# A change to a kernel

A Trainium2 kernel in raw Bass. Each change is traced through the code before it is run; then its result is given, and at the end why.

## The inputs

From the reference program:

~~~python
kernel_name = 'mk_macaron_d1_jaxref_r8_90f061'
~~~

The reference program's inputs, by name, type and shape:

~~~text
L0_attn_x: float32 [8, 1024, 128]
L0_attn_W_in: float32 [128, 772]
L0_attn_conv_w: float32 [512, 4]
L0_attn_conv_b: float32 [512]
L0_attn_dt_bias: float32 [4]
L0_attn_A_log: float32 [4]
L0_attn_D: float32 [4]
L0_attn_norm_w: float32 [256]
L0_attn_W_out: float32 [256, 128]
L0_ffn_router_w: float32 [8, 128]
L0_ffn_w_gate: float32 [8, 128, 256]
L0_ffn_w_up: float32 [8, 128, 256]
L0_ffn_w_down: float32 [8, 256, 128]
~~~

## The kernel

This version passes the check below. Parts that the changes do not touch are left out, as marked.

~~~python
import concourse.bass as bass
from concourse import mybir
from contextlib import ExitStack
P = 128
D = 128
BATCH, SEQ = 8, 1024
N = BATCH * SEQ
TILES = N // P
E = 8
H = 256
WROW = 4 * H + 4 * D
DOWN = 4 * H
LN_EPS = 1e-5
INNER = 2 * D
HEADS, HD = 4, 64
STATE = 128
# ... lines 17 to 20 left out
CT = SEQ // P
# ... lines 22 to 34 left out
        self.index, self.first, self.tiles, self.pair = index, first, tiles, pair
# ... lines 36 to 52 left out
class Chain:
    def __init__(self, eng, sem, base=0):
        self.eng, self.sem, self.base, self.n = eng, sem, base, 0
    def __call__(self, ins):
        ins.then_inc(self.sem, 1)
        self.n += 1
        self.eng.wait_ge(self.sem, self.base + self.n)
def bc(ap, shape):
    return ap.broadcast_to(shape)
# ... lines 62 to 64 left out
def build(nc, io, out):
    ctx = ExitStack()
    with ctx:
        def sb(name, shape, dt=fp32):
            return ctx.enter_context(nc.sbuf_tensor(name, shape, dt))
        def sem(name):
            return ctx.enter_context(nc.semaphore(name))
# ... lines 72 to 82 left out
        upto = sb("upto", [P, P])
        after = sb("after", [P, P])
# ... lines 85 to 102 left out
        xd_dram = [nc.dram_tensor(f"x_dispatched{h}", ((2 * (n + SPARE) - 1) * P, D), fp32, kind="Internal").ap()
                   for h, n in enumerate(X_HOMES)]
        yd_dram = [nc.dram_tensor(f"y_dispatched{h}", ((2 * (n + SPARE) - 1) * P, D), fp32, kind="Internal").ap()
                   for h, n in enumerate(Y_HOMES)]
# ... lines 107 to 112 left out
        class Norms:
# ... lines 114 to 128 left out
            def factors(self, dve, chain, b):
# ... lines 130 to 137 left out
                nc.vector.scalar_tensor_tensor(out=self.shift[:], in0=self.mv[:, :, 0], scalar=-1.0, in1=self.rstd[:],
                                               op0=ALU.mult, op1=ALU.mult).then_inc(self.s_factors, 1)
# ... lines 140 to 146 left out
            def plus(self, act, b, h, more=None, shift=None):
                more = self.more[:] if more is None else more
# ... lines 149 to 155 left out
        class MixerWeights:
# ... lines 157 to 178 left out
            def dve(self, dve, step):
# ... lines 180 to 186 left out
                else:
                    for k in range(2):
                        c(nc.vector.tensor_scalar(w_out[:, k, :], w_out[:, k, :], self.norm_w[:, k:k + 1], None, ALU.mult))
# ... lines 190 to 193 left out
            def dve_end(self, dve):
                dve.wait_ge(self.s_a, 1)
                self.c(nc.vector.tensor_scalar(neg_a[:], neg_a[:], -1.0, None, ALU.mult))
        class Setup:
            FILLS = [(0, 0, 15), (1, 0, 31), (2, 0, 31), (0, 15, 39), (1, 31, 47), (3, 0, 55), (2, 31, 39)]
            def __init__(self):
# ... lines 200 to 207 stand in the diff
                self.s_fill = [sem(f"filled{n}") for n in range(len(self.FILLS))]
            def load_x(self, sp, b):
                sp.dma_start(x_sb[:, CT * b:CT * b + CT, :],
# ... lines 211 to 220 stand in the diff
                at = first * P
                for n, r in (((end - first) // 4 * 4, 4), ((end - first) % 4, (end - first) % 4)):
                    if n:
                        to = xd_dram[home][at:at + n * P, :].rearrange("(j p r) d -> p j (r d)", p=P, r=r)
                        eng.dma_start(to, bc(zeros[:, 0:r * D].unsqueeze(1), list(to.shape))).then_inc(self.s_fill[part], 16)
                        at += n * P
            def wait_filled(self, eng, part):
# ... lines 228 to 234 stand in the diff
                nc.scalar.activation(down[:, :, 0, :], down[:, :, 1, :].bitcast(fp32), ACT.Copy).then_inc(self.s_high, 1)
            def low(self, dve, e):
                dve.wait_ge(self.s_high, e + 1)
                w = w_res[:, e, :]
                down = w[:, DOWN:].rearrange("p (c k d) -> p c k d", c=2, k=2)
                nc.vector.tensor_tensor(w[:, 2 * H:4 * H], w[:, 2 * H:4 * H].bitcast(fp32), w[:, 0:2 * H].bitcast(fp32),
                                        ALU.subtract)
                nc.vector.tensor_tensor(down[:, :, 1, :], down[:, :, 1, :].bitcast(fp32), down[:, :, 0, :].bitcast(fp32),
                                        ALU.subtract).then_inc(self.s_split, 1)
            def store(self, sp, e):
# ... lines 245 to 251 stand in the diff
                nc.gpsimd.memset(ident[:], 0.0)
                c(nc.gpsimd.memset(earlier8[:], 1.0))
                up = dict(pattern=[[1, P]], base=0, channel_multiplier=-1, fill=0.0)
                down = dict(pattern=[[-1, P]], base=0, channel_multiplier=1)
                nc.gpsimd.affine_select(out=ident[:], in_=ident[:], compare_op=ALU.not_equal, fill=1.0, **down)
                nc.gpsimd.affine_select(out=before_bf[:], in_=ones_bf[:], compare_op=ALU.is_gt, **up)
                nc.gpsimd.affine_select(out=upto[:], in_=ones[:], compare_op=ALU.is_ge, **up)
                nc.gpsimd.affine_select(out=after[:], in_=ones[:], compare_op=ALU.is_gt, fill=0.0, **down)
                nc.gpsimd.affine_select(out=earlier8[:], in_=earlier8[:], compare_op=ALU.is_gt,
                                        pattern=[[1, E], [-1, E]], base=0, channel_multiplier=0, fill=0.0)
                for to, pattern, base in ((rank8, [[-1, E]], E), (thresh, [[P, MOST]], 0),
                                          (tile_no, [[1, 2 * (MOST + SPARE)]], 0)):
                    last = nc.gpsimd.iota(to[:], pattern=pattern, base=base, channel_multiplier=0,
# ... lines 265 to 270 stand in the diff
        class Combine:
            s_back = [sem(f"rows_back{i}") for i in range(4)]
            s_one = sem("first_added")
            s_both = sem("both_added")
            def __init__(self, tb, layer, groups):
                self.shift = TILES * layer
                self.rows = [yd_dram[g.y_home][0:(2 * g.pairs - 1) * P, :] for g in groups for _ in range(g.tiles)]
                self.y_in = [[tb(f"y_in{i}{k}", [P, D]) for k in range(2)] for i in range(4)]
# ... lines 279 to 290 left out
            def dve(self, dve, t):
# ... lines 292 to 294 left out
                nc.vector.scalar_tensor_tensor(out=x_sb[:, t, :], in0=y[0][:], scalar=gate[:, 0, t:t + 1],
                                               in1=x_sb[:, t, :], op0=ALU.mult, op1=ALU.add).then_inc(self.s_one, 1)
                dve.wait_ge(self.s_one, n + 1)
                nc.vector.scalar_tensor_tensor(out=x_sb[:, t, :], in0=y[1][:], scalar=gate[:, 1, t:t + 1],
                                               in1=x_sb[:, t, :], op0=ALU.mult, op1=ALU.add).then_inc(self.s_both, 1)
        class Router:
# ... lines 301 to 351 left out
            def factors(self, dve, c, first, n):
# ... lines 353 to 355 left out
                nc.vector.scalar_tensor_tensor(out=self.shift[:, 0:n], in0=self.mv[:, 0:n, 0], scalar=-1.0,
                                               in1=self.rstd[:, 0:n], op0=ALU.mult, op1=ALU.mult).then_inc(self.s_ms, 1)
            def norm(self, act, k, part, first):
                act.wait_ge(self.s_ms, part + 1)
                self.normed(act, k, first, self.rstd[:], self.shift[:])
            def normed(self, act, k, first, rstd, shift):
                for t in (2 * k, 2 * k + 1):
                    j = t - first
                    last = nc.scalar.activation(xn_sb[:, t, :], x_sb[:, t, :], ACT.Identity,
                                                bias=shift[:, j:j + 1], scale=rstd[:, j:j + 1])
                last.then_inc(self.s_xn, 1)
# ... lines 367 to 372 left out
            def xT_copy(self, act, k, ps):
                need(act, self.s_lg, k - 3)
                act.wait_ge(self.s_tr, k + 1)
                nc.scalar.activation(self.xT[k % 4][:], ps, ACT.Copy).then_inc(self.s_xT, 1)
# ... lines 377 to 403 left out
            def select(self, dve, c, g):
# ... lines 405 to 410 left out
                nc.vector.tensor_copy(self.tsum[:], self.base[:]).then_inc(self.s_ts, 1)
# ... lines 412 to 422 left out
            def bases(self, dve, c, g, ps, ps_total):
                n = g.tiles
                full = [P, n, E]
                at = self.at[:, 0:n, :]
# ... lines 427 to 439 left out
            def rows(self, dve, c, g):
                n = g.tiles
                tiles = slice(g.first, g.end)
                work, work2, at = self.work[:, 0:n, :], self.work2[:, 0:n], self.at[:, 0:n, :]
# ... lines 444 to 485 left out
        class Experts:
            def __init__(self, tag, tb, groups, router, two_banks):
# ... lines 488 to 505 left out
                self.s_sg = sem(f"{tag}_silu")
# ... lines 507 to 517 left out
            def rows(self, home, i):
                at = 2 * (i - self.group[i].pair) * P
                return home[at:at + self.live(i) * P, :].rearrange("(j p) d -> p j d", p=P)
            def load(self, sp, i):
# ... lines 522 to 524 left out
                sp.dma_start(self.xr[i % XB][:, 0:self.live(i), :], self.rows(xd_dram[self.group[i].x_home], i)).then_inc(self.s_xr[i % XB], 16)
            def store(self, sp, i):
                sp.wait_ge(self.s_y, i + 1)
                need(sp, self.s_yo[i % 2], 16 * (i // 2))
                sp.dma_start(self.rows(yd_dram[self.group[i].y_home], i), self.yr[i % 2][:, 0:self.live(i), :]).then_inc(self.s_yo[i % 2], 16)
# ... lines 530 to 576 left out
            def down(self, pe, i):
                pe.wait_ge(self.s_hl, i + 1)
                self.out_bank_free(pe, i)
                for u in range(self.live(i)):
                    w = self.weights(i, u)
                    to = self.out_bank(i)[:, u * 2 * D:(u + 1) * 2 * D]
                    for c in range(2):
                        at = DOWN + c * 2 * D
# ... lines 585 to 587 left out
            def silu(self, act, i):
# ... lines 589 to 591 left out
                nc.scalar.activation(self.sg[i % 2][:, 0:n, :], b_gu[i % 2][:].rearrange("p (u f) -> p u f", u=2)[:, 0:n, 0:H],
                                     ACT.Silu).then_inc(self.s_sg, 1)
# ... lines 594 to 599 left out
            def x_high(self, act, i):
# ... lines 601 to 603 left out
                nc.scalar.activation(self.xh[i % 3][:, 0:n], b_x[:, 0:n], ACT.Copy).then_inc(self.s_xh, 1)
            def out_low(self, act, i):
# ... lines 606 to 608 left out
                nc.scalar.activation(self.yl[i % 2][:, 0:n, :], both[:, 0:n, 1, :], ACT.Copy).then_inc(self.s_ylow, 1)
            def hidden(self, dve, i):
                dve.wait_ge(self.s_sg, i + 1)
# ... lines 612 to 616 left out
            def hidden_low(self, dve, i):
# ... lines 618 to 620 left out
                nc.vector.tensor_tensor(self.hl[i % 2][:, 0:n, :], b_h[:, 0:n * P].rearrange("p (u f) -> p u f", f=P),
                                        self.hh[i % 2][:, 0:n, :].bitcast(fp32), ALU.subtract).then_inc(self.s_hl, 1)
# ... lines 623 to 668 left out
        def mixer(tmp, r, s_w2, setup):
            def tb(name, shape, dt=fp32):
                return tmp.enter_context(nc.sbuf_tensor(name, shape, dt))
            combine = Combine(tb, 0, LAYER1)
            xTb = [tb("xT_high", [D, 4 + SEQ], f32r), tb("xT_low", [D, 4 + SEQ], f32r)]
# ... lines 674 to 676 left out
            dt = [tb(f"dt{s}", [P, CT, HEADS]) for s in range(2)]
            da = [tb(f"da{s}", [P, CT, HEADS]) for s in range(2)]
            e1 = tb("softplus_e", [P, CT, HEADS])
            e2 = tb("softplus_s", [P, CT, HEADS])
# ... lines 681 to 690 stand in the diff
            state = tb("state", [STATE, HEADS, HD])
            y = [tb(f"y{i}", [P, HEADS, HD]) for i in range(2)]
            junk = tb("squares", [P, INNER])
            junk2 = tb("squares2", [P, D])
            yT = tb("yT", [P, INNER])
            ob = [tb(f"out_rows{s}", [P, CT, D]) for s in range(2)]
            ssq = [tb(f"ssq{s}", [P, CT]) for s in range(2)]
            ssq2 = [tb(f"ssq2{s}", [P, CT]) for s in range(2)]
            tn = tb("newton", [P, 3 * CT])
            var3 = tb("factor_var", [P, 3 * CT])
            rstd3 = tb("factor_rstd", [P, 3 * CT])
            mv2 = tb("factor_moments", [P, 2 * CT, 2])
            shift2 = tb("factor_shift", [P, 2 * CT])
            rstd_one = tb("factor_rstd_and_one", [P, CT])
            stmp = tb("state_decayed", [STATE, HEADS, HD])
            b_acc, b_z, b_seg, b_g, b_tok, b_y, b_up = banks[0:2], banks[2], banks[3], banks[4], banks[5], banks[6], banks[7]
# ... lines 707 to 712 left out
            s_zc = sem("m_z_copied")
            s_si = sem("m_silu")
            s_sz = sem("m_silu_z")
# ... lines 716 to 731 stand in the diff
            s_yd = sem("m_y_read")
            s_y = sem("m_y")
            s_yt = sem("m_y_turned")
# ... lines 735 to 739 left out
            s_zz = sem("m_pad")
            s_fac = sem("m_factors")
            B = BATCH
# ... lines 743 to 747 left out
            STATS, MOMENTS, NORM, TURN, LOGITS, CHOOSE, COUNTS = (6, 7), 9, 10, 11, 13, 14, 15
            LAST_OF = {g.end // CT - 1: g for g in LAYER2}
            GROUP_OF = [g for g in LAYER2 for _ in range(g.tiles // CT)]
            KS = CT // 2
            SEND = [CT * g.end // CT + COUNTS + 1 for g in LAYER2[0:2]]
# ... lines 753 to 755 left out
            def since(t, b, stage):
                return t - (CT * (b + 1) + stage)
            def sends(t):
                for g in LAYER2[0:2]:
                    at = g.first + 2 * (t - SEND[g.index])
                    if g.first <= at < g.end:
                        return range(at, at + 2)
                return range(0)
            AHEAD = 2 * CT + 6
            with nc.Block() as block:
                @block.gpsimd
# ... lines 767 to 772 stand in the diff
                            pool.wait_ge(s_y, t - 1)
                        nc.gpsimd.tensor_tensor(xsd[t % 2][:], tok[t % 2][:, 0:INNER].rearrange("p (h d) -> p h d", d=HD),
                                                bc(d_skip[:].unsqueeze(2), [P, HEADS, HD]), ALU.mult).then_inc(s_xd, 1)
# ... lines 776 to 779 left out
                    for t in range(TILES):
                        if t + 1 < TILES:
                            skip(t + 1)
                        if t + AHEAD + 2 < TILES:
                            combine.pool(pool, t + AHEAD + 2)
                        if t == SEND[0]:
                            setup.wait_filled(pool, 5)
                        for n in sends(t):
                            r.scatter(pool, GROUP_OF[n // CT], n)
                @block.sync
# ... lines 790 to 795 stand in the diff
                        for e in range(E // 2 * half, E // 2 * (half + 1)):
                            sp.dma_start(w_res[:, e, :].bitcast(fp32), w_dram[e * P:(e + 1) * P, :]).then_inc(s_w2, 16)
                @block.tensor
                def _(pe):
# ... lines 800 to 807 left out
                    def conv(b, g, first_tap=0, last_tap=CONV_K - 1):
# ... lines 809 to 815 left out
                        for tap in range(first_tap, last_tap + 1):
                            at = 1 + tap + 512 * h
                            for i, (w, x) in enumerate(((0, 0), (0, 1), (1, 0))):
                                last = pe.matmul(acc[:], wc[w][:, tap, k * P:(k + 1) * P], xTb[x][:, at:at + 512],
# ... lines 820 to 822 left out
                    def zdt(b, c):
                        n = CT * b + c
                        pe.wait_ge(s_xl, 2 * b + 2)
                        z_bank_free(pe)
                        at = 4 + P * c
                        for i, (x, w) in enumerate(((0, 0), (0, 1), (1, 0))):
# ... lines 829 to 840 stand in the diff
                            pe.wait_ge(*g_read[0])
                    def front(t):
                        b, c = divmod(t, CT)
                        cols = slice(c * P, (c + 1) * P)
                        cs = cT[b % 2]
# ... lines 846 to 848 left out
                        pe.wait_ge(s_da, b + 1)
                        for j, k in enumerate((0, 1, 2)):
                            last = pe.transpose(b_tok[:, j * P:(j + 1) * P], cs[k][:, cols], ident[:])
                        if c == 0:
                            every = da[b % 2][:].rearrange("p c h -> p (c h)")
                            at, n = INNER + STATE, CT * HEADS
                            pe.matmul(b_tok[:, at:at + n], upto[:], every, start=True, stop=True)
                            last = pe.matmul(b_tok[:, at + n:at + 2 * n], ones[:], every, start=True, stop=True)
# ... lines 857 to 866 stand in the diff
                        if t >= 1:
                            pe.wait_ge(s_yd, t)
                            pe.wait_ge(s_st, t)
                            if 2 <= t <= FREE:
                                pe.wait_ge(s_yc, t - 1)
                        if c:
                            pe.matmul(b_y[:, INNER:], cT[b % 2][3][:, c * P:(c + 1) * P],
# ... lines 874 to 880 stand in the diff
                    def turn_y(t):
                        pe.wait_ge(s_y, t + 1)
                        if t < FREE:
                            pe.wait_ge(s_st, t + 1)
                        else:
                            pe.wait_ge(s_ce, 8 * B)
# ... lines 887 to 891 left out
                    def project(t):
                        pe.wait_ge(s_yc, t + 1)
                        z_bank_free(pe)
                        for k in range(2):
                            last = pe.matmul(b_z[:, 0:D], yT[:, k * P:(k + 1) * P], w_out[:, k, :],
                                             start=(k == 0), stop=(k == 1))
                        last.then_inc(s_o, 1)
                        used[1] += 1
                    pe.wait_ge(s_zz, 2)
                    turn(0)
                    for g in range(8):
                        conv(0, g)
                        zdt(0, g)
# ... lines 905 to 910 stand in the diff
                        b, c = divmod(t, CT)
                        more = b + 1 < B
                        if t + 1 < TILES:
                            front(t + 1)
                        if c == 5 and b + 2 < B:
                            turn(b + 2)
                        convs = [(b + ahead, g) for ahead, g in CONVS[c] if b + ahead < B and (ahead, g) != EARLY]
# ... lines 918 to 923 left out
                        if more and c < ZSTEPS:
# ... lines 925 to 927 left out
                        if t >= 1:
                            project(t - 1)
                        if t <= FREE:
# ... lines 931 to 936 stand in the diff
                            h = since(t, q, TURN)
                            if h in (0, 1):
                                g_bank_free(pe)
                                for n in range(2):
                                    r.turn(pe, KS * q + 2 * h + n, b_g[:, n * 2 * P:(n + 1) * 2 * P], 4)
                                g_read[0] = (r.s_xT, KS * q + 2 * h + 2)
                            if since(t, q, LOGITS) == 0:
                                g_bank_free(pe)
                                for n in range(KS):
                                    r.logits(pe, KS * q + n, b_g[:, n * 2 * E:(n + 1) * 2 * E], q)
                                g_read[0] = (r.s_lread, q + 1)
# ... lines 948 to 954 left out
                def _(act):
                    def x_high(b):
                        for h in range(2):
# ... lines 958 to 961 left out
                            nc.scalar.activation(xTb[0][:, 4 + 512 * h:516 + 512 * h], b_acc[h][:], ACT.Copy).then_inc(s_xh, 1)
# ... lines 963 to 970 left out
                    def z_copy(b, c):
                        act.wait_ge(s_z, CT * b + c + 1)
                        nc.scalar.activation(zr[b % 2][:, c, :], b_z[:, 0:ZW], ACT.Copy).then_inc(s_zc, 1)
                    def silus(b):
# ... lines 975 to 978 left out
                            last = nc.scalar.activation(cT[b % 2][k][:], cT[b % 2][k][:], ACT.Silu)
                        last.then_inc(s_si, 1)
                        nc.scalar.activation(zr[b % 2][:, :, 0:INNER], zr[b % 2][:, :, 0:INNER], ACT.Silu).then_inc(s_sz, 1)
# ... lines 982 to 995 stand in the diff
                        act.wait_ge(s_tk, t + 1)
                        if t >= 2:
                            act.wait_ge(s_mid, t - 1)
                            act.wait_ge(s_xd, t - 1)
                        n = INNER + STATE
                        nc.scalar.activation(tok[i][:, 0:n], b_tok[:, 0:n], ACT.Copy).then_inc(s_tc, 1)
                        if c == 0:
                            if b >= 2:
                                act.wait_ge(s_y, CT * (b - 1))
                            nc.scalar.activation(exs[b % 2][:].rearrange("p k c h -> p (k c h)"),
                                                 b_tok[:, n:n + 2 * CT * HEADS], ACT.Exp)
                        act.wait_ge(s_sg, t + 1)
                        nc.scalar.activation(seg[i][:].rearrange("p h i -> p (h i)"), b_seg[:], ACT.Exp).then_inc(s_eg, 1)
                    def y_copy(t):
# ... lines 1010 to 1012 left out
                        nc.scalar.activation(yT[:], turned_y(t), ACT.Copy).then_inc(s_yc, 1)
# ... lines 1014 to 1033 left out
                        if g in (4, 5):
                            act.wait_ge(norms.s_factors, 2)
                            norms.act(act, 1, g - 4)
# ... lines 1037 to 1044 stand in the diff
                    for h in range(2):
                        norms.plus(act, 1, h)
                    conv_copy(1, 2)
                    for t in range(TILES):
                        b, c = divmod(t, CT)
# ... lines 1050 to 1057 stand in the diff
                            y_copy(t - 1)
                        if more and c < ZSTEPS:
                            z_copy(b + 1, 2 * c)
                        for ahead, g in CONVS[c]:
                            if b + ahead < B:
# ... lines 1063 to 1065 left out
                        if more and c < ZSTEPS:
                            z_copy(b + 1, 2 * c + 1)
                        for q in range(ROUTED):
                            h = since(t, q, TURN)
                            if h in (0, 1):
# ... lines 1071 to 1082 stand in the diff
                        if b + 2 < B and c in (6, 7):
                            norms.plus(act, b + 2, c - 6, rstd_one[:], shift2[:, 0:CT])
                        if more and c == 5:
                            silus(b + 1)
                    y_copy(TILES - 1)
                    out_copy(TILES - 1)
                @block.vector
                def _(dve):
                    ch = Chain(dve, norms.s_chain, norms.chained)
                    rc = Chain(dve, r.s_ch)
# ... lines 1093 to 1097 left out
                    def x_low(b):
                        for h in range(2):
                            dve.wait_ge(s_xh, 2 * b + h + 1)
                            cols = slice(4 + 512 * h, 516 + 512 * h)
                            nc.vector.tensor_tensor(xTb[1][:, cols], b_acc[h][:], xTb[0][:, cols].bitcast(fp32),
                                                    ALU.subtract).then_inc(s_xl, 1)
# ... lines 1104 to 1110 left out
                    def dt_end(b):
                        d = dt[b % 2]
                        dve.wait_ge(s_d1, b + 1)
                        ch(nc.vector.tensor_scalar(e3[:], e2[:], 2.0, None, ALU.add))
                        ch(nc.vector.reciprocal(e3[:], e3[:]))
                        ch(nc.vector.tensor_tensor(e2[:], e2[:], e3[:], ALU.mult))
                        ch(nc.vector.tensor_tensor(e1[:], e2[:], e2[:], ALU.mult))
                        ch(nc.vector.tensor_scalar(e3[:], e1[:], 2.0 / 15, None, ALU.mult))
                        for n in (13, 11, 9, 7, 5, 3):
                            ch(nc.vector.scalar_tensor_tensor(out=e3[:], in0=e3[:], scalar=2.0 / n, in1=e1[:], op0=ALU.add, op1=ALU.mult))
                        ch(nc.vector.scalar_tensor_tensor(out=e3[:], in0=e3[:], scalar=2.0, in1=e2[:], op0=ALU.add, op1=ALU.mult))
                        ch(nc.vector.scalar_tensor_tensor(out=d[:], in0=d[:], scalar=0.0, in1=e3[:], op0=ALU.max, op1=ALU.add))
# ... lines 1123 to 1147 stand in the diff
                        hd = [P, HEADS, HD]
                        up = b_up[:, 0:INNER].rearrange("p (h d) -> p h d", d=HD)
                        yd, yo = (b_y[:, n * INNER:(n + 1) * INNER].rearrange("p (h d) -> p h d", d=HD) for n in range(2))
                        if c:
                            ch(nc.vector.tensor_tensor(stmp[:], state[:], bc(exs[b % 2][:, 1, c, :].unsqueeze(2), hd), ALU.mult))
                        dve.wait_ge(s_mid, t + 1)
                        if c:
                            nc.vector.tensor_tensor(state[:], stmp[:], up, ALU.add).then_inc(s_st, 1)
# ... lines 1156 to 1161 left out
                        if c:
                            ch(nc.vector.tensor_tensor(y[i][:], yo, bc(exs[b % 2][:, 0, c, :].unsqueeze(2), hd), ALU.mult))
                            ch(nc.vector.tensor_tensor(y[i][:], y[i][:], xsd[i][:], ALU.add))
                            nc.vector.tensor_tensor(y[i][:], y[i][:], yd, ALU.add).then_inc(s_yd, 1)
                        else:
                            nc.vector.tensor_tensor(y[i][:], xsd[i][:], yd, ALU.add).then_inc(s_yd, 1)
                        dve.wait_ge(s_yd, t + 1)
                        dve.wait_ge(s_sz, b + 1)
                        nc.vector.tensor_tensor(y[i][:], y[i][:], zr[b % 2][:, c, 0:INNER].rearrange("p (h d) -> p h d", d=HD),
                                                ALU.mult).then_inc(s_y, 1)
                        dve.wait_ge(s_st, t + 1)
                    def factors(b):
# ... lines 1174 to 1188 left out
                        if 2 <= b < B:
                            dve.wait_ge(r.s_xn, KS * (b - 2))
# ... lines 1191 to 1198 left out
                        if b < B:
                            nc.vector.scalar_tensor_tensor(out=shift2[:, 0:high - CT], in0=mv2[:, 0:high - CT, 0], scalar=-1.0,
                                                           in1=rstd3[:, CT:high], op0=ALU.mult, op1=ALU.mult).then_inc(s_fac, 1)
                    def finish_rows(b):
                        dve.wait_ge(norms.s_plus, 2 * b + 2)
                        for c in range(CT):
                            last = nc.vector.scalar_tensor_tensor(out=x_sb[:, CT * b + c, :], in0=ob[b % 2][:, c, :],
                                                                  scalar=rstd3[:, c:c + 1], in1=x_sb[:, CT * b + c, :],
                                                                  op0=ALU.mult, op1=ALU.add)
# ... lines 1208 to 1212 left out
                    norms.factors(dve, ch, 1)
                    for t in range(2 * CT, AHEAD):
                        residual(t)
# ... lines 1216 to 1221 stand in the diff
                        if b + 1 < B and c == 4:
                            dt_raw(b + 1)
                        if t + 1 < TILES:
                            mix(t + 1)
                        if b + 2 < B and c == 5:
                            x_low(b + 2)
                        after_mid(t)
                        if t + AHEAD < TILES:
                            residual(t + AHEAD)
                        if c == 1:
# ... lines 1232 to 1239 stand in the diff
                                    at = CT * q + 4 * n
                                    r.stats(dve, rc, range(at, at + 4), CT * q)
                            if since(t, q, LOGITS) == 0:
                                r.take(dve, CT * q, CT, GROUP_OF[q].first, b_g[:, 0:CT * E], q)
                            if since(t, q, CHOOSE) == 0 and q in LAST_OF:
# ... lines 1245 to 1247 left out
                            if since(t, q, COUNTS) == 0 and q in LAST_OF:
# ... lines 1249 to 1255 left out
        R_LG, R_TOT = 2 * P, 2 * P + MOST * E
        b_rx = b_r[:, 0:2 * P]
        def logits_at(g, k):
            at = R_LG + (2 * k - g.first) * E
            return b_r[:, at:at + 2 * E]
        def counts_at(g, bank=b_r):
            return bank[:, 0:g.tiles * E], bank[:, R_TOT:R_TOT + E]
        class Beside:
# ... lines 1264 to 1287 left out
            def dve(self, dve, c, i):
                if i == self.chosen:
                    n = self.g.end - self.part_first
                    at = (self.part_first - self.g.first) * E
# ... lines 1292 to 1302 left out
        def first_stage(tmp, mixer_weights, setup):
            def tb(name, shape, dt=fp32):
                return tmp.enter_context(nc.sbuf_tensor(f"f1_{name}", shape, dt))
# ... lines 1306 to 1323 left out
            with nc.Block() as block:
                @block.sync
                def _(sp):
                    setup.load_x(sp, 0)
                    sp.dma_start(rw_sb[:], io["router_wT"]).then_inc(setup.s_rw, 16)
# ... lines 1329 to 1340 left out
                    sp.wait_ge(setup.s_wst, 16 * E)
                    ex.wait_stored(sp, PAIRS1)
                @block.gpsimd
                def _(pool):
                    setup.pool(pool)
                    for g in LAYER1:
                        setup.wait_filled(pool, g.index)
# ... lines 1348 to 1355 left out
                def _(pe):
                    pe.wait_ge(setup.s_const, 1)
                    pe.wait_ge(setup.s_rw, 16)
# ... lines 1359 to 1365 left out
                    for i in range(-4, PAIRS1 + 2):
                        if i == 0:
                            pe.wait_ge(setup.s_split, E)
# ... lines 1369 to 1404 left out
                def _(dve):
                    c = Chain(dve, r.s_ch)
                    ln_chain = Chain(dve, norms.s_chain)
                    def loaded(g):
                        for b in range(g.first // CT, (g.end + CT - 1) // CT):
                            dve.wait_ge(setup.s_x[b], 16)
# ... lines 1411 to 1423 left out
                    dve.wait_ge(setup.s_const, 1)
# ... lines 1425 to 1432 left out
                    for i in range(-4, PAIRS1 + 2):
                        ex.dve_step(dve, i)
                        for s in beside:
# ... lines 1436 to 1439 left out
                            if s.start > 0 and n in (0, 1):
                                at = s.g.first + n * s.g.tiles // 2
# ... lines 1442 to 1460 left out
        def last_stage(tmp, r, s_w2, setup):
# ... lines 1462 to 1480 left out
            with nc.Block() as block:
# ... lines 1482 to 1494 left out
                def _(pool):
                    setup.wait_filled(pool, 6)
# ... lines 1497 to 1541 left out
        setup = Setup()
# ... lines 1543 to 1552 left out
def kernel(**inputs):
# ... lines 1554 to 1563 left out
    arrays, io = {}, {}
    for name in _INS:
        a = np.ascontiguousarray(given[name])
        arrays[f"in_{name}_dram"] = a
        io[name] = nc.dram_tensor(f"in_{name}_dram", a.shape, mybir.dt.from_np(a.dtype), kind="ExternalInput").ap()
# ... lines 1569 to 1572 left out
~~~

## The check

Each version is built for the chip and then run in the instruction-level simulator with its race detector on. The run must end, and the outputs must be finite and agree with the reference within bounds. A version can fail by a data race, a semaphore race, a deadlock, NaN or inf, wrong values, a read of memory that it has not written, or a refusal by the build. The simulator fills memory that was never written with NaN and refuses most reads of bytes that still belong to an earlier tile.

## Change 1, to the kernel above

~~~diff
--- before.py
+++ after.py
@@ -200,8 +200,9 @@
                 self.s_x = [sem(f"x_loaded{b}") for b in range(BATCH)]
                 self.s_rw = sem("router_loaded")
                 self.s_const = sem("constants_made")
+                self.s_made = sem("constants_chain")
                 self.s_zero = sem("zeros_made")
-                self.s_raw = [sem(f"raw_loaded{e}") for e in range(E)]
+                self.s_raw = [sem(f"raw_loaded{n}") for n in range(E // 2)]
                 self.s_high = sem("weights_high")
                 self.s_split = sem("weights_split")
                 self.s_wst = sem("weights_stored")
@@ -211,10 +212,10 @@
                              io["x"][b * SEQ:(b + 1) * SEQ, :].rearrange("(t p) d -> p t d", p=P)).then_inc(self.s_x[b], 16)
             def load_raw(self, sp, e):
                 raw = w_res[:, e, :].bitcast(fp32)
-                sp.dma_start(raw[:, 2 * H:3 * H], io["w_gate"][e]).then_inc(self.s_raw[e], 16)
-                sp.dma_start(raw[:, 3 * H:4 * H], io["w_up"][e]).then_inc(self.s_raw[e], 16)
+                sp.dma_start(raw[:, 2 * H:3 * H], io["w_gate"][e]).then_inc(self.s_raw[e // 2], 16)
+                sp.dma_start(raw[:, 3 * H:4 * H], io["w_up"][e]).then_inc(self.s_raw[e // 2], 16)
                 sp.dma_start(raw[:, DOWN:].rearrange("p (c k d) -> p c k d", c=2, k=2)[:, :, 1, :],
-                             io["w_down"][e].rearrange("(c p) d -> p c d", p=P)).then_inc(self.s_raw[e], 16)
+                             io["w_down"][e].rearrange("(c p) d -> p c d", p=P)).then_inc(self.s_raw[e // 2], 16)
             def fill(self, eng, part):
                 home, first, end = self.FILLS[part]
                 eng.wait_ge(self.s_zero, 1)
@@ -228,7 +229,7 @@
                 _, first, end = self.FILLS[part]
                 eng.wait_ge(self.s_fill[part], 16 * (((end - first) // 4 > 0) + ((end - first) % 4 > 0)))
             def high(self, act, e):
-                act.wait_ge(self.s_raw[e], 48)
+                act.wait_ge(self.s_raw[e // 2], 96)
                 w = w_res[:, e, :]
                 nc.scalar.activation(w[:, 0:2 * H], w[:, 2 * H:4 * H].bitcast(fp32), ACT.Copy)
                 down = w[:, DOWN:].rearrange("p (c k d) -> p c k d", c=2, k=2)
@@ -245,7 +246,7 @@
                 sp.wait_ge(self.s_split, e + 1)
                 sp.dma_start(w_dram[e * P:(e + 1) * P, :], w_res[:, e, :].bitcast(fp32)).then_inc(self.s_wst, 16)
             def pool(self, pool):
-                c = Chain(pool, sem("constants_chain"))
+                c = Chain(pool, self.s_made)
                 nc.gpsimd.memset(zeros[:], 0.0).then_inc(self.s_zero, 1)
                 nc.gpsimd.memset(ones[:], 1.0)
                 nc.gpsimd.memset(ones_bf[:], 1.0)
@@ -265,6 +266,7 @@
                                           allow_small_or_imprecise_dtypes=True)
                 c(last)
                 pool.sem_inc(self.s_const, 1)
+                self.made = c.n
         gate = sb("gate", [P, 2, TILES])
         row = [sb("row1", [P, TILES], i32), sb("row2", [P, TILES], i32)]
         expert_of = sb("expert_of", [P, 2 * max(PAIRS1, PAIRS2)], i32)
@@ -681,10 +683,19 @@
             e3 = tb("softplus_q", [P, CT, HEADS])
             tok = [tb(f"tok{i}", [P, INNER + STATE]) for i in range(2)]
             exs = [tb(f"chunk_decay{i}", [P, 2, CT, HEADS]) for i in range(2)]
-            dam = [tb(f"da_masked{i}", [P, HEADS, P]) for i in range(2)]
             seg = [tb(f"decay{i}", [P, HEADS, P]) for i in range(2)]
-            gm = tb("g_masked", [P, P])
-            mm = [tb(f"mix{i}", [P, HEADS, P]) for i in range(2)]
+            PIECES = 3
+            ROWS = HEADS * CT
+            STEP = 1.5 * 2 ** 14
+            da_parts = tb("da_parts", [P, 2, ROWS])
+            rest = tb("cum_rest", [2 * ROWS, P])
+            pieces = tb("cum_pieces", [2 * ROWS, PIECES, P], bf16)
+            own = tb("cum_own_head", [64, HEADS], bf16)
+            at_i = tb("cum_at_i", [64, HEADS, CT, P], bf16)
+            at_j = tb("cum_at_j", [64, CT, P], bf16)
+            later = tb("later_masked", [P, HEADS, P], bf16)
+            ident_bf = tb("ident_bf", [P, P], bf16)
+            cum_dram = nc.dram_tensor("cum_pieces_dram", (2, PIECES, HEADS, CT * P), bf16, kind="Internal").ap()
             xdt = [tb(f"x_dt{i}", [P, HEADS, HD]) for i in range(2)]
             xw = [tb(f"x_end{i}", [P, HEADS, HD]) for i in range(2)]
             xsd = [tb(f"x_skip{i}", [P, HEADS, HD]) for i in range(2)]
@@ -716,16 +727,19 @@
             s_d0 = sem("m_dt_raw")
             s_d1 = sem("m_dt_exp")
             s_da = sem("m_da")
-            s_dm = sem("m_da_masked")
+            s_dq = sem("m_da_parts")
+            s_ct = sem("m_cum_rows")
+            s_cr = sem("m_cum_rows_read")
+            s_pc = sem("m_cum_pieces")
+            s_pd = sem("m_cum_pieces_stored")
+            s_rl = [sem(f"m_cum_loaded{h}") for h in range(2)]
             s_xd = sem("m_x_skip")
             s_tk = sem("m_tokens_turned")
             s_tc = sem("m_tokens_copied")
             s_g = sem("m_g")
-            s_gm = sem("m_g_masked")
             s_sg = sem("m_segments")
             s_eg = sem("m_decays")
             s_mm = sem("m_mix")
-            s_x1 = sem("m_x_dt")
             s_xw = sem("m_x_end")
             s_mid = sem("m_y_and_update")
             s_st = sem("m_state")
@@ -767,6 +781,22 @@
                 def _(pool):
                     nc.gpsimd.memset(xTb[0][:, 0:4].bitcast(fp32), 0.0).then_inc(s_zz, 1)
                     nc.gpsimd.memset(xTb[1][:, 0:4].bitcast(fp32), 0.0).then_inc(s_zz, 1)
+                    pc = Chain(pool, setup.s_made, setup.made)
+                    nc.gpsimd.memset(at_j[:], 1.0)
+                    nc.gpsimd.memset(ident_bf[:], 0.0)
+                    nc.gpsimd.memset(later[:], 0.0)
+                    pc(nc.gpsimd.memset(own[:], 0.0))
+                    nc.gpsimd.affine_select(out=ident_bf[:], in_=ident_bf[:], compare_op=ALU.not_equal, fill=1.0,
+                                            pattern=[[-1, P]], base=0, channel_multiplier=1)
+                    nc.gpsimd.affine_select(out=later[:], in_=later[:], compare_op=ALU.is_ge, fill=-30000.0,
+                                            pattern=[[0, HEADS], [1, P]], base=0, channel_multiplier=-1)
+                    for part in range(2):
+                        for piece in range(PIECES):
+                            pc(nc.gpsimd.affine_select(out=own[:], in_=own[:], compare_op=ALU.not_equal, fill=-1.0,
+                                                       pattern=[[-1, HEADS]], base=-(32 * part + PIECES + HEADS * piece),
+                                                       channel_multiplier=1))
+                    nc.gpsimd.tensor_copy(at_i[:].rearrange("p h c i -> p h (c i)"),
+                                          bc(own[:].unsqueeze(2), [64, HEADS, CT * P])).then_inc(s_zz, 1)
                     def skip(t):
                         pool.wait_ge(s_tc, t + 1)
                         if t >= 2:
@@ -790,6 +820,27 @@
                 def _(sp):
                     setup.fill(sp, 5)
                     setup.fill(sp, 6)
+                    sp.wait_ge(s_zz, 3)
+                    for b in range(B):
+                        sp.wait_ge(s_pc, b + 1)
+                        if b:
+                            sp.wait_ge(s_rl[0], 64 * b)
+                            sp.wait_ge(s_rl[1], 64 * b)
+                        for part in range(2):
+                            sp.dma_start(cum_dram[part].rearrange("k h (c i) -> (h c) k i", i=P),
+                                         pieces[ROWS * part:ROWS * (part + 1), :, :]).then_inc(s_pd, 16)
+                        sp.wait_ge(s_pd, 32 * (b + 1))
+                        for half in range(2):
+                            if b:
+                                sp.wait_ge(s_sg, CT * (b - 1) + CT // 2 * (half + 1))
+                            cs = slice(CT // 2 * half, CT // 2 * (half + 1))
+                            cols = slice(CT // 2 * half * P, CT // 2 * (half + 1) * P)
+                            for part in range(2):
+                                at = 32 * part
+                                sp.dma_start(at_i[at:at + PIECES, :, cs, :].rearrange("k h c i -> k h (c i)"),
+                                             cum_dram[part][:, :, cols]).then_inc(s_rl[half], 16)
+                                sp.dma_start(at_j[at + PIECES:at + PIECES + HEADS * PIECES, cs, :].rearrange("r c i -> r (c i)"),
+                                             cum_dram[part].rearrange("k h n -> (k h) n")[:, cols]).then_inc(s_rl[half], 16)
                     for half, done in ((0, TILES - CT), (1, TILES)):
                         sp.wait_ge(s_mid, done)
                         sp.wait_ge(s_y, done)
@@ -829,12 +880,20 @@
                             last = pe.matmul(b_z[:, 0:ZW], xTb[x][:, at:at + P], wz[w][:], start=(i == 0), stop=(i == 2))
                         last.then_inc(s_z, 1)
                         used[0] += 1
-                    used = [0, 0]
+                    used = [0, 0, 0]
                     def z_bank_free(pe):
                         if used[0]:
                             pe.wait_ge(s_zc, used[0])
                         if used[1]:
                             pe.wait_ge(s_q2, used[1])
+                        if used[2]:
+                            pe.wait_ge(s_cr, used[2])
+                    def cum_rows(b):
+                        pe.wait_ge(s_dq, b + 1)
+                        z_bank_free(pe)
+                        pe.matmul(b_z[0:2 * ROWS, 320:320 + P], da_parts[:].rearrange("p k n -> p (k n)"), upto[:],
+                                  start=True, stop=True).then_inc(s_ct, 1)
+                        used[2] += 1
                     g_read = [None]
                     def g_bank_free(pe):
                         if g_read[0]:
@@ -857,10 +916,17 @@
                         last.then_inc(s_tk, 1)
                         g_bank_free(pe)
                         pe.matmul(b_g[:, 0:P], cs[2][:, cols], cs[3][:, cols], start=True, stop=True).then_inc(s_g, 1)
-                        g_read[0] = (s_gm, t + 1)
-                        pe.wait_ge(s_dm, t + 1)
-                        pe.matmul(b_seg[:], after[:], dam[t % 2][:].rearrange("p h i -> p (h i)"), start=True,
-                                  stop=True).then_inc(s_sg, 1)
+                        g_read[0] = (s_mm, t + 1)
+                        if t == 0:
+                            pe.wait_ge(s_zz, 3)
+                        if c % (CT // 2) == 0:
+                            pe.wait_ge(s_rl[2 * c // CT], 64 * (b + 1))
+                        pe.matmul(b_seg[:], ident_bf[:], later[:].rearrange("p h i -> p (h i)"), start=True, stop=False)
+                        for part in range(2):
+                            rows = slice(32 * part, 32 * part + PIECES * (1 + HEADS))
+                            last = pe.matmul(b_seg[:].rearrange("p (h i) -> p h i", i=P), at_j[rows, c, :], at_i[rows, :, c, :],
+                                             start=False, stop=(part == 1))
+                        last.then_inc(s_sg, 1)
                     def mid(t):
                         b, c = divmod(t, CT)
                         i = t % 2
@@ -874,7 +940,7 @@
                                       state[:].rearrange("p h d -> p (h d)"), start=True, stop=True)
                         pe.wait_ge(s_mm, t + 1)
                         for h in range(HEADS):
-                            pe.matmul(b_y[:, h * HD:(h + 1) * HD], mm[i][:, h, :], xdt[i][:, h, :], start=True, stop=True)
+                            pe.matmul(b_y[:, h * HD:(h + 1) * HD], seg[i][:, h, :], xdt[i][:, h, :], start=True, stop=True)
                         pe.wait_ge(s_xw, t + 1)
                         pe.matmul(b_up[:, 0:INNER], tok[i][:, INNER:INNER + STATE], xw[i][:].rearrange("p h d -> p (h d)"),
                                   start=True, stop=True).then_inc(s_mid, 1)
@@ -905,6 +971,7 @@
                     turn(1)
                     conv(1, 0)
                     conv(1, 1)
+                    cum_rows(0)
                     front(0)
                     conv(1, 2)
                     for t in range(TILES):
@@ -931,6 +998,8 @@
                             mid(t)
                         if more and c < ZSTEPS:
                             zdt(b + 1, 2 * c + 1)
+                        if c == 5 and more:
+                            cum_rows(b + 1)
                         if c == 5 and b + 2 < B:
                             conv(b + 2, EARLY[1])
                         for q in range(ROUTED):
@@ -982,14 +1051,6 @@
                     def dt_exp(b):
                         act.wait_ge(s_d0, b + 1)
                         nc.scalar.activation(e2[:], e1[:], ACT.Exp, scale=-1.0).then_inc(s_d1, 1)
-                    def mask(t):
-                        b, c = divmod(t, CT)
-                        act.wait_ge(s_da, b + 1)
-                        if t >= 2:
-                            act.wait_ge(s_sg, t - 1)
-                        for h in range(HEADS):
-                            last = nc.scalar.activation(dam[t % 2][:, h, :], upto[:], ACT.Copy, scale=da[b % 2][:, c, h:h + 1])
-                        last.then_inc(s_dm, 1)
                     def front(t):
                         i = t % 2
                         b, c = divmod(t, CT)
@@ -1037,8 +1098,6 @@
                     x_high(1)
                     dt_exp(0)
                     silus(0)
-                    mask(0)
-                    mask(1)
                     conv_copy(1, 0)
                     conv_copy(1, 1)
                     front(0)
@@ -1050,8 +1109,8 @@
                         more = b + 1 < B
                         if t + 1 < TILES:
                             front(t + 1)
-                        if t + 2 < TILES:
-                            mask(t + 2)
+                        if more and c == 4:
+                            dt_exp(b + 1)
                         if b + 2 < B and c == 5:
                             x_high(b + 2)
                         if t >= 1:
@@ -1071,12 +1130,11 @@
                                 act.wait_ge(r.s_tr, KS * q + 2 * h + 2)
                                 for n in range(2):
                                     r.xT_copy(act, KS * q + 2 * h + n, b_g[:, n * 2 * P:(n + 1) * 2 * P])
-                            if since(t, q, NORM) == 0:
+                            h = since(t, q, NORM)
+                            if h in (0, 1):
                                 act.wait_ge(s_fac, q + 3)
-                                for n in range(KS):
-                                    r.normed(act, KS * q + n, CT * q, rstd3[:, 2 * CT:], shift2[:, CT:])
-                        if more and c == 4:
-                            dt_exp(b + 1)
+                                for n in range(2):
+                                    r.normed(act, KS * q + 2 * h + n, CT * q, rstd3[:, 2 * CT:], shift2[:, CT:])
                         if b + 2 < B and c in (3, 4):
                             act.wait_ge(s_fac, b + 1)
                             norms.act(act, b + 2, c - 3, rstd3[:, CT:2 * CT], shift2[:, 0:CT])
@@ -1123,25 +1181,37 @@
                         ch(nc.vector.tensor_tensor(da[b % 2][:], d[:], bc(neg_a[:].unsqueeze(1), [P, CT, HEADS]), ALU.mult))
                         nc.vector.tensor_scalar(da[b % 2][:], da[b % 2][:], FLOOR, None, ALU.max).then_inc(s_da, 1)
                         dve.wait_ge(s_da, b + 1)
+                        coarse, fine = (da_parts[:, k, :].rearrange("p (h c) -> p c h", c=CT) for k in range(2))
+                        if b:
+                            dve.wait_ge(s_ct, b)
+                        ch(nc.vector.tensor_scalar(coarse, da[b % 2][:], STEP, None, ALU.add))
+                        ch(nc.vector.tensor_scalar(coarse, coarse, -STEP, None, ALU.add))
+                        nc.vector.tensor_tensor(fine, da[b % 2][:], coarse, ALU.subtract).then_inc(s_dq, 1)
+                    def cum_pieces(b):
+                        rows = b_z[0:2 * ROWS, 320:320 + P]
+                        dve.wait_ge(s_ct, b + 1)
+                        if b:
+                            dve.wait_ge(s_pd, 32 * b)
+                        ch(nc.vector.tensor_copy(pieces[:, 0, :], rows))
+                        nc.vector.tensor_tensor(rest[:], rows, pieces[:, 0, :], ALU.subtract).then_inc(s_cr, 1)
+                        dve.wait_ge(s_cr, b + 1)
+                        ch(nc.vector.tensor_copy(pieces[:, 1, :], rest[:]))
+                        nc.vector.tensor_tensor(pieces[:, 2, :], rest[:], pieces[:, 1, :], ALU.subtract).then_inc(s_pc, 1)
                     def mix(t):
                         b, c = divmod(t, CT)
                         i = t % 2
-                        dve.wait_ge(s_g, t + 1)
-                        if t >= 1:
-                            dve.wait_ge(s_mm, t)
-                        nc.vector.tensor_tensor(gm[:], b_g[:, 0:P], upto[:], ALU.mult).then_inc(s_gm, 1)
                         dve.wait_ge(s_tc, t + 1)
                         if t >= 2:
                             dve.wait_ge(s_mid, t - 1)
                         hd = [P, HEADS, HD]
-                        nc.vector.tensor_tensor(xdt[i][:], tok[i][:, 0:INNER].rearrange("p (h d) -> p h d", d=HD),
-                                                bc(dt[b % 2][:, c, :].unsqueeze(2), hd), ALU.mult).then_inc(s_x1, 1)
+                        ch(nc.vector.tensor_tensor(xdt[i][:], tok[i][:, 0:INNER].rearrange("p (h d) -> p h d", d=HD),
+                                                   bc(dt[b % 2][:, c, :].unsqueeze(2), hd), ALU.mult))
                         dve.wait_ge(s_eg, t + 1)
-                        dve.wait_ge(s_gm, t + 1)
-                        nc.vector.tensor_tensor(mm[i][:], seg[i][:], bc(gm[:].unsqueeze(1), [P, HEADS, P]), ALU.mult
+                        nc.vector.tensor_tensor(xw[i][:], xdt[i][:], bc(seg[i][:, :, P - 1:P], hd), ALU.mult).then_inc(s_xw, 1)
+                        dve.wait_ge(s_g, t + 1)
+                        dve.wait_ge(s_xw, t + 1)
+                        nc.vector.tensor_tensor(seg[i][:], seg[i][:], bc(b_g[:, 0:P].unsqueeze(1), [P, HEADS, P]), ALU.mult
                                                 ).then_inc(s_mm, 1)
-                        dve.wait_ge(s_x1, t + 1)
-                        nc.vector.tensor_tensor(xw[i][:], xdt[i][:], bc(seg[i][:, :, P - 1:P], hd), ALU.mult).then_inc(s_xw, 1)
                     def after_mid(t):
                         b, c = divmod(t, CT)
                         i = t % 2
@@ -1216,6 +1286,7 @@
                     x_low(1)
                     dt_raw(0)
                     dt_end(0)
+                    cum_pieces(0)
                     mix(0)
                     for t in range(TILES):
                         b, c = divmod(t, CT)
@@ -1232,8 +1303,10 @@
                             factors(b)
                         if b >= 1 and c == 2:
                             finish_rows(b - 1)
+                        if b + 1 < B and c == 4:
+                            dt_end(b + 1)
                         if b + 1 < B and c == 5:
-                            dt_end(b + 1)
+                            cum_pieces(b + 1)
                         for q in range(ROUTED):
                             for n in range(2):
                                 if since(t, q, STATS[n]) == 0:
~~~

### Trace

1. Hunks in order.
- `s_made` added; `s_raw` goes from 8 semaphores to 4, three loads per expert on `e // 2`.
- `high` waits for 96.
- `setup.pool` chains on `s_made` and records `self.made`.
- `dam`, `gm`, `mm` leave; `da_parts`, `rest`, `pieces`, `own`, `at_i`, `at_j`, `later`, `ident_bf`, `cum_dram` arrive.
- `s_dm`, `s_gm`, `s_x1` leave; `s_dq`, `s_ct`, `s_cr`, `s_pc`, `s_pd`, `s_rl[2]` arrive.
- Pool builds the constants, with a third `s_zz` increment.
- SP stores the pieces to DRAM and reloads them in halves.
- PE: `cum_rows` into `b_z[0:64, 320:448]`; `b_seg` from three matmuls; `mid` uses `seg`.
- ACT: `mask` gone, `dt_exp` earlier, `normed` split over two steps.
- DVE: `dt_end` at c==4, `cum_pieces` at c==5, `mix` reordered.

2. `s_raw`: two experts × three DMAs × 16 = 96, so the wait is the full count and no partial mixture meets it. The order of the `load_raw` calls is left out. Semaphores: three plus four go, seven come, and `s_made` replaces the old chain semaphore. Net zero.

3. Space per partition. Out: 4096 (`dam`) + 512 + 4096 (`mm`) = 8704 B. In: 256 + 512 + 768 + 8 + 8192 + 2048 + 1024 + 256 = 13064 B. Growth is 4360 B; the total cannot be formed from the printed lines.

4. Pool constants. `pc` starts at base `setup.made`, the count the first chain reached on the same semaphore. The wait after `memset(own)` covers the three earlier memsets: each Q7 core handles its instructions in order, and completion needs all eight. Selects on `own` are chained one by one. The copy into `at_i` follows the last wait and raises `s_zz` to 3. PE's early `wait_ge(s_zz, 2)` still needs both pad memsets, since Pool's third increment comes later. SP and `front(0)` wait for 3 before touching `at_i`, `at_j`, `later`, `ident_bf`.

5. Layout. `own` gets -1 where p = 32·part + 3 + 4·piece + h. The `at_j` load fills rows at+3 .. at+14 in `(k h)` order, row 4k+h, which is the same. Rows at+0..2 of `at_j` stay 1 and those of `at_i` take the pieces for i. The slice has 3·(1+4) = 15 rows. The product is cum_i − cum_j per head. `later` keeps 0 where i − j >= 0 and is about -30000 otherwise, so the exponential yields 0 where `gm` used `upto`. The masking is kept.

6. Arithmetic. STEP = 24576 lies where fp32 spacing is 2^-9, so `coarse` is a multiple of 2^-9 and `fine` the remainder. `da_parts` columns are (h c), and the matmul with `upto` gives inclusive sums on 64 partitions. Three bf16 pieces carry about 24 bits. FLOOR is left out; for moderate `da` the masked sums stay very negative.

7. DRAM shapes. Store: source [32, 3, 128]; destination `(h c) k i` has h step 1024 = 8·128, so it merges to [32, 3, 128]. Loads: [3, 4, 512] and [12, 512] on both sides. All are bf16, with partitions in dim 0 and no cast.

8. DRAM and load order. For b, the two stores give `s_pd` 32(b+1), awaited before loading. Each half gets 4 × 16 = 64. Before store b both halves are at 64b, so all earlier reads of `cum_dram` have landed. Half 0 of b = 1 waits `s_sg` 4, half 1 waits 8; for b = 7 these are 52 and 56, exactly the last readers of those columns. PE waits 64(b+1) at c = 0 and c = 4 (`2 * c // CT` = 0, 1). DVE overwrites `pieces` only after `s_pd` 32b. All are full counts.

9. Bank `b_z`. Does `cum_rows` collide with z or projection reads? It calls `z_bank_free`, which waits for all z copies and `s_q2`. Later writers wait for `s_cr`, raised by the subtraction that last reads `rows`. Its start clears bits over the bank, but no other group is open there. 64 rows × 128 columns end at column 448 of 512.

10. Deadlock at a middle chunk. At c==4, ACT runs `front(t+1)` then `dt_exp(b+1)`, which needs DVE's `dt_raw(b+1)`, first in DVE's step t. DVE runs `dt_end(b+1)` after `after_mid(t)`. At c==5 PE, after `mid(t)`, runs `cum_rows(b+1)`; DVE answers after `after_mid(t)` with `cum_pieces`; PE's next `project` waits for `s_cr`. SP then loads, and `front(CT*(b+1))` comes at c==7. No back edge appears. Prologue: `cum_rows(0)` follows `conv(1, 1)`, while DVE has `x_low(1)`, `dt_raw(0)`, `dt_end(0)` first and ACT reaches `dt_exp(0)` after `x_high(1)`. It runs through.

11. Removed `s_dm` wait: did it protect `b_seg` from being overwritten while ACT reads? `mask(t)` was issued after `front(t-1)` on ACT, so it did imply that read was over. The remaining guard would be in lines 846 to 848 of PE's `front`, left out. `exs` is read from `b_tok` after `s_tc` is raised, and `front(t)` writes `b_tok` before the old `s_dm` wait, so the passing code must wait there on a later ACT event; the first later increment in ACT's `front` is `s_eg`. That supports a guard for `b_seg`, but is inference.

12. `mix`. `xdt` is chained; `xw` reads the unscaled last column of `seg` before the in-place product, separated by `wait_ge(s_xw, t + 1)`. The product takes one PSUM input, `b_g`. `g_read` is now `s_mm`, so PE cannot reuse `b_g` early. ACT rewrites `seg[i]` after `s_mid` >= t-1, which follows the matmuls of t-2 that read it.

13. Split `normed`. Pairs 0 and 1 run at stage 10, pairs 2 and 3 at 11. TURN at 11 needs pairs 0, 1 and at 12 pairs 2, 3, each one step later. The columns of `rstd3` that `normed` reads are rewritten only at the next sequence's c==1, after its `s_xn` wait.

14. Row tiles. `rows` starts at 0 and then 32, K = 15, both accumulating into `b_seg`. The Trainium skill's PSUM page warns that TensorE writes from different row tiles of one tiling mode to the same bank can collide, and nothing stands between these two matmuls. On silicon this is a real hazard. The TensorE page says MATMULs start and end in program order, yet also that tiles overlap, so order alone does not clear the bank. Whether the simulator's detector separates row tiles within one engine is not stated. Operand legality itself holds: start 32, N = 512, one bank, start only on the first.

15. Weighing. Counts, shapes, masks, bank handover and progress all close. Ranked risks: the row-tile pair on `b_seg` (a bank conflict, if the detector models it), then the unseen `b_seg` guard, then 4360 B of growth. The riskiest new access otherwise is the half-reload of `at_i`, closed by `sp.wait_ge(s_sg, CT * (b - 1) + CT // 2 * (half + 1))`. The forecast is a pass, with the bank conflict as the main reservation.

Verdict before the run: it passes the check (chance of passing: 66 in 100).

### Result

The version failed with a data race.

~~~text
PsumBankConflict: PSUM bank conflict (core 0): PE WRITE(banks2) and the earlier PE WRITE(banks2) both use PSUM bank 3, partitions 0-31, and nothing orders them: the earlier instruction is PE instruction #1996 and engine PE is only synchronized with PE instructions through #1988. PSUM collision: two Tensor Engine matmuls from different row tiles (stationary operands at SBUF partitions 0 and 32, tiling mode 32x128) write the same PSUM bank quadrant (partitions 0-127 and 0-127) without ordering. The PE array runs different row tiles of one tiling mode concurrently; on trn2 this is NRT error 1004 (PSUM_COLLISION) at 4 or more fp32 columns per matmul and silently wrong sums at 1-2 columns.
Prior Instruction I-12465 :  PE Matmult out=[dt.float32@banks2_set+512:[[1024, 128], [1, 512]]] in=[dt.bfloat16@cum_at_i_set:[[4096, 15], [1024, 4], [1, 128]], dt.bfloat16@cum_at_j_set:[[1024, 15], [1, 128]]] start_tensor_calc=False stop_tensor_calc=False tile_size=(32, 128) tile_position=(0, 0) 
Current Instruction I-12466 :  PE Matmult out=[dt.float32@banks2_set+512:[[1024, 128], [1, 512]]] in=[dt.bfloat16@cum_at_i_set+131072:[[4096, 15], [1024, 4], [1, 128]], dt.bfloat16@cum_at_j_set+32768:[[1024, 15], [1, 128]]] start_tensor_calc=False stop_tensor_calc=True tile_size=(32, 128) tile_position=(32, 0)  update:S[m_segments]++1
~~~

## Trying a fix

Step 14 found this. The two `start=False` matmuls, with stationary rows of `at_j` starting at partitions 0 and 32 (`tile_size=(32, 128)`), both write `b_seg`, bank 3. I-12465 and I-12466 are that pair, and PE is synchronized only through instruction #1988.

~~~diff
--- before.py
+++ after.py
@@ -923,9 +923,6 @@
                             pe.wait_ge(s_rl[2 * c // CT], 64 * (b + 1))
                         pe.matmul(b_seg[:], ident_bf[:], later[:].rearrange("p h i -> p (h i)"), start=True, stop=False)
-                        for part in range(2):
-                            rows = slice(32 * part, 32 * part + PIECES * (1 + HEADS))
-                            last = pe.matmul(b_seg[:].rearrange("p (h i) -> p h i", i=P), at_j[rows, c, :], at_i[rows, :, c, :],
-                                             start=False, stop=(part == 1))
-                        last.then_inc(s_sg, 1)
+                        pe.matmul(b_seg[:].rearrange("p (h i) -> p h i", i=P), at_j[:, c, :], at_i[:, :, c, :],
+                                  start=False, stop=True).then_inc(s_sg, 1)
                     def mid(t):
                         b, c = divmod(t, CT)
~~~

One matmul over all 64 rows leaves no second row tile. Rows 15 to 31 and 47 to 63 of `at_i` are zero from `own`, while `at_j` holds 1 there, so they add nothing. Both loads and the constants are already awaited. No semaphore or space is added, and `s_sg` still rises once. The risks are rounding, now that coarse and fine share one sum, and a hidden later fault such as the unseen `b_seg` guard. A pass is more likely. Chance of passing: 77 in 100.

The patched version passed the check.

The run confirms the cause: with one 64-row matmul per chunk the bank conflict is gone, and no fault behind it shows, though the patched version was not run on a chip. The patch cures the fault, since only one row position is left in this accumulation. It gives up the separate coarse and fine matmuls. The forecast's "now that coarse and fine share one sum" is not quite right: both parts accumulated into `b_seg` before the patch too. What changes is that one matmul now adds them together before the result reaches PSUM, and the run tests that rounding only within the check's bounds.

## Why change 1 failed

The Trainium skill's PSUM page gives the rule: two TensorE writes from different row tiles of one tiling mode into one bank × quadrant collide, and software has to order them, because queue order does not. Before the change `b_seg` took a single matmul per chunk, with `after` on all 128 partitions, so no second row tile existed. The fault is real on a chip: that page reports error 1004 for such a pair at four or more fp32 columns, and here there are 512.

The trace in hindsight. Step 14 found the pair, with K = 15 and starts 0 and 32, and then left it open: "Whether the simulator's detector separates row tiles within one engine is not stated." Step 15 turned that into a pass. The check includes a race detector, and the PSUM page gives measured error 1004 for such a pair. With `b_seg` the target twice, the same 512 columns and no wait, every call of `front` meets it. That should have decided the forecast.

Step 14's conclusion that order alone does not clear the bank was right, so the claim in step 15 that "bank handover" closes was false.

Step 11 is also wrong for chunk 1. The old prologue issued `mask(0)` and `mask(1)` before `front(0)`, so `s_dm` at 2 did not imply that ACT's `front(0)` had read `b_seg`. This has no part in the reported conflict.

Step 5 already held what the repair needed: `own` is -1 only in the rows that it lists, so the rows of `at_i` between and after the two parts are zero. One matmul over all 64 rows of the patched version therefore forms the same products.

To carry over. When two matmuls use different row tiles of one tiling mode, that is, small-K stationary operands that start at different row-tile partitions, check whether they write the same PSUM bank and quadrant, whether or not they belong to one accumulation. TensorE program order does not make that safe: order them by a wait, give each row tile its own bank, or merge them into one matmul as here.
